# A change to a kernel

A Trainium2 kernel in Tile. Each change is traced through the code before it is run; then its result is given, and at the end why.

## The inputs

From the reference program:

~~~python
kernel_name = 'mk_prb_d1_jaxref_r4_a6d52a'
~~~

The reference program's inputs, by name, type and shape:

~~~text
L0_attn_x: float32 [1, 4096, 256]
L0_attn_Wq: float32 [256, 256]
L0_attn_bq: float32 [256]
L0_attn_Wk: float32 [256, 256]
L0_attn_bk: float32 [256]
L0_attn_Wv: float32 [256, 256]
L0_attn_bv: float32 [256]
L0_attn_Wo: float32 [256, 256]
L0_attn_bo: float32 [256]
L0_attn_gamma: float32 [256]
L0_attn_beta: float32 [256]
L0_attn_W1: float32 [256, 1024]
L0_attn_b1: float32 [1024]
L0_attn_W2: float32 [1024, 256]
L0_attn_b2: float32 [256]
L0_ffn_gate_w: float32 [8, 256]
L0_ffn_gate_b: float32 [8]
L0_ffn_up_w: float32 [8, 816, 256]
L0_ffn_up_b: float32 [8, 816]
L0_ffn_gp_w: float32 [8, 816, 256]
L0_ffn_gp_b: float32 [8, 816]
L0_ffn_down_w: float32 [8, 256, 816]
L0_ffn_down_b: float32 [8, 256]
~~~

## The kernel

This version passes the check below. Parts that the changes do not touch are left out, as marked.

~~~python
from contextlib import ExitStack
import concourse.bass as bass
import concourse.tile as tile
from concourse import mybir
from concourse.masks import make_identity
from concourse._compat import with_exitstack
F32 = mybir.dt.float32
F16 = mybir.dt.float16
I32 = mybir.dt.int32
AF = mybir.ActivationFunctionType
ALU = mybir.AluOpType
AX = mybir.AxisListType
ET = mybir.EngineType
PSUM = bass.MemoryType.PSUM
P = 128
S = 4096
D = 256
DC = D // P
H = 8
DH = D // H
WIN = 64
F1 = 1024
FC1 = F1 // P
E = 8
FE = 816
FCE = -(-FE // P)
REM = FE % P
REM_UP = P // 2
FM = FE - REM
FCM = FM // P
FCH = FCM // 2
NT = S // P
G = 512
NG = S // G
TG = G // P
B = 2 * P
TB = B // P
TILES = (2 * S - E) // P + E
PAIRS = 2 * S // B
SINGLES = TILES - PAIRS * TB
MOST = S // B
MAYBE_PAIRS = (PAIRS - 2, PAIRS - 1)
MAYBE_SINGLES = (0, 1, 2)
PAIR = [(u * TB, TB, u) for u in range(PAIRS)]
SINGLE = [(PAIRS * TB + k, 1, PAIRS + k) for k in range(SINGLES)]
UNITS = [u for u in PAIR if u[2] not in MAYBE_PAIRS]
for _n, _k in enumerate(k for k in range(SINGLES) if k not in MAYBE_SINGLES):
    UNITS.insert(4 * _n + 3, SINGLE[_k])
ALWAYS = len(UNITS)
MAYBE = [SINGLE[0], PAIR[PAIRS - 2], SINGLE[1], PAIR[PAIRS - 1], SINGLE[2]]
UNITS += MAYBE
BLOCKS = len(UNITS)
GW, UW, RW, BW = 0, DC * FM, 2 * DC * FM, 2 * DC * FM + DC * P
GU = BW + 2 * FCM + 1
DN = FCE * D
HQ = 4
AHEAD = 4
WARM = 40
EPS = 1e-5
MASKED = -1e30
LOWEST = -3e38
@with_exitstack
def block_kernel(ctx: ExitStack, tc: tile.TileContext, a: dict, out: bass.AP):
# ... lines 64 to 66 left out
    def pool(stack, name, side=left, bufs=1, **kw):
        return stack.enter_context(
            tc.tile_pool(name=name, bufs=bufs, side=side, reuse_waits="tile", **kw)
        )
# ... lines 71 to 74 left out
    dram = ctx.enter_context(tc.tile_pool(name="dram", bufs=1, space=bass.MemoryType.DRAM))
    psm = ctx.enter_context(tc.tile_pool(name="psm", bufs=7, space=PSUM))
    pso = ctx.enter_context(tc.tile_pool(name="pso", bufs=1, space=PSUM))
    xnd = dram.tile([S, D], F32, tag="xnd", name="xnd")
    x1d = dram.tile([S, D], F32, tag="x1d", name="x1d")
    done = dram.tile([TILES * P, D], F32, tag="done", name="done")
    def rows(table, at, n):
        return table[at * P : (at + n) * P, :].rearrange("(t p) d -> p t d", p=P)
    def bank(name):
        return psm.tile([P, G], F32, tag="bank", name=name)
    def halves(pb):
        return pb.rearrange("p (t n) -> p t n", t=2)
    ident = const.tile([P, P], F32, tag="ident", name="ident")
# ... lines 88 to 92 left out
    def column(name, n, where=const, queue=nc.sync):
        t = where.tile([P, n], F32, tag=name, name=name)
        queue.dma_start(out=t, in_=a[name])
        return t
    def row(name, n=D, where=const, queue=nc.sync):
        t = where.tile([P, n], F32, tag=name, name=name)
        queue.dma_start(out=t, in_=a[name].partition_broadcast(P))
        return t
    def matrix(where, name, n, chunks, queue=nc.sync):
        t = where.tile([P, chunks, n], F32, tag=name, name=name)
        queue.dma_start(out=t, in_=a[name].rearrange("(c p) n -> p c n", p=P))
        return t
    slot = const.tile([P, 2, NT], I32, tag="slot", name="slot")
    share = const.tile([P, 2, NT], F32, tag="share", name="share")
    expert = const.tile([P, BLOCKS], I32, tag="expert", name="expert")
    expert_then = const.tile([P, BLOCKS], I32, tag="expert_then", name="expert_then")
    token = const.tile([P, TILES], I32, tag="token", name="token")
    used = const.tile([P, len(MAYBE)], I32, tag="used", name="used")
    mv2 = const.tile([P, NT, 2], F32, tag="mv2", name="mv2")
    def bcast(ap, n, at):
        shape = list(ap.shape)
        shape.insert(at, n)
        return ap.unsqueeze(at).to_broadcast(shape)
    eps = const.tile([P, 1], F32, tag="eps", name="eps")
    nc.gpsimd.memset(eps, EPS)
    def root_of(mv, n, name):
        y = small.tile([P, n], F32, tag=f"y{n}", name=f"y_{name}")
        nc.scalar.activation(y, mv[:, :, 1], AF.Sqrt, bias=eps)
        return y
    def rstd_of(mv, y, n, name):
        nc.vector.reciprocal(y, y)
        yield
        t = small.tile([P, n], F32, tag=f"t{n}", name=f"t_{name}")
        nc.vector.tensor_tensor(t, y, y, ALU.mult)
        yield
        nc.vector.scalar_tensor_tensor(t, mv[:, :, 1], EPS, t, ALU.add, ALU.mult)
        yield
        nc.vector.tensor_scalar(t, t, -0.5, 1.5, ALU.mult, ALU.add)
        yield
        r = small.tile([P, n], F32, tag=f"r{n}", name=f"r_{name}")
        nc.vector.tensor_tensor(r, y, t, ALU.mult)
        yield r
    def moments(mv, x, name):
        st = small.tile([P, 6], F32, tag="st", name=f"st_{name}")
        nc.vector.bn_stats(st, x)
        nc.vector.bn_aggr(mv, st)
    def expert_of(b):
        column = UNITS[b][2]
        table = expert_then if b < 2 and gus else expert
        return table[0:1, column : column + 1]
    gus, downs = {}, {}
    other = {}
    def load_gu(b):
        e = nc.sync.value_load(expert_of(b), min_val=0, max_val=E - 1)
        w = other.get(b, wexp).tile([P, GU], F32, tag="wg", name=f"wg{b}")
        nc.sync.dma_start(
            out=w, in_=a["gate_up"][bass.ds(e, 1), :, :].rearrange("e p n -> p (e n)")
        )
        return w
    def load_down(b):
        e = nc.sync.value_load(expert_of(b), min_val=0, max_val=E - 1)
        w = other.get(b, wexp).tile([P, DN], F32, tag="wd", name=f"wd{b}")
        nc.sync.dma_start(out=w, in_=a["down"][bass.ds(e, 1), :, :].rearrange("e p n -> p (e n)"))
        return w
    att = ctx.enter_context(ExitStack())
    wqkv = pool(att, "wqkv", right)
    mask = wqkv.tile([P, 3, 2 * P], F32, tag="mask", name="mask")
    first_keys = wqkv.tile([P, P], F32, tag="first_keys", name="first_keys")
    second_keys = wqkv.tile([P, P], F32, tag="second_keys", name="second_keys")
    bqs = wqkv.tile([P, DC], F32, tag="bqs", name="bqs")
    xnT = wqkv.tile([P, DC, S + 2 * WIN], F32, tag="xnT", name="xnT")
# ... lines 164 to 167 left out
    def project(w, c, lo, n, name):
        pb = bank(f"{name}_{c}")
        for k in range(DC):
            nc.tensor.matmul(
                pb[:, 0:n],
                w[:, k, c * P : (c + 1) * P],
                xnT[:, k, lo : lo + n],
                start=(k == 0),
                stop=(k == DC - 1),
            )
        return pb
    def keys(g, c):
        list(keys_(g, c))
    def queries(g, c):
        list(queries_(g, c))
    def values(b, n, early):
        list(values_(b, n, early))
    def keys_(g, c):
        n = G if g < NG else P
        if g < NG and c == 0:
            kts[g] = kv.tile([P, DC, G + P], F32, tag="kt", name=f"kt{g}", bufs=AHEAD + 1)
        pb = project(Wk, c, g * G, n, f"k{g}")
        yield
        bias = bk[:, c : c + 1]
        if g < NG:
            nc.scalar.activation(kts[g][:, c, 0:G], pb, AF.Identity, bias=bias)
        if g > 0:
            nc.scalar.activation(kts[g - 1][:, c, G:], pb[:, 0:P], AF.Identity, bias=bias)
    def queries_(g, c):
        if c == 0:
            qts[g] = kv.tile([P, DC, G], F32, tag="qt", name=f"qt{g}", bufs=AHEAD)
        pb = project(Wq, c, WIN + g * G, G, f"q{g}")
        yield
        nc.scalar.activation(
            qts[g][:, c, :], pb, AF.Identity, bias=bqs[:, c : c + 1], scale=float(DH) ** -0.5
        )
    def values_(b, n, early):
        vt = kv.tile([P, n, D], F32, tag=f"vt{n}", name=f"vt{b}", bufs=2 * AHEAD + 2 if n == 2 else 1)
# ... lines 206 to 225 left out
            def keep(base, step, channel, m=mask[:, kind, :]):
                nc.gpsimd.affine_select(
                    out=m,
                    in_=m,
                    compare_op=ALU.is_ge,
                    fill=MASKED,
                    base=base,
                    pattern=[[step, 2 * P]],
                    channel_multiplier=channel,
                )
# ... lines 236 to 252 left out
    with ExitStack() as early:
        route = pool(early, "route")
        def cube(name, n=1):
            shape = [P, NT, E] if n == 1 else [P, n, NT, E]
            return route.tile(shape, F32, tag=name, name=name)
        def col(name, n=1):
            shape = [P, NT] if n == 1 else [P, n, NT]
            return route.tile(shape, F32, tag=name, name=name)
        warm = small.tile([P, 1], F32, tag="warm", name="warm")
        nc.scalar.activation(warm, eps, AF.Sqrt)
        def counted(name, pattern, base, channel, shape, dtype=F32):
            whole = route.tile([P] + shape, I32, tag=f"{name}_i", name=f"{name}_i")
            nc.gpsimd.iota(whole, pattern, base=base, channel_multiplier=channel)
            t = route.tile([P] + shape, dtype, tag=name, name=name)
            nc.gpsimd.tensor_copy(t, whole)
            return t
        idx = counted("idx", [[0, NT], [1, E]], -E, 0, [NT, E])
        PAD = NT // 2
        run = [
            route.tile([P, PAD + NT, E], F16, tag=f"run{k}", name=f"run{k}") for k in range(2)
# ... lines 273 to 275 left out
        below = route.tile([P, P], F16, tag="below", name="below")
        ones = route.tile([P, P], F16, tag="ones", name="ones")
# ... lines 278 to 289 left out
        ends = [
            route.tile([P, 2, E + E], F32, tag=f"ends{k}", name=f"ends{k}") for k in range(2)
# ... lines 292 to 294 left out
        QT = NT // 2
        once = {n: counted(f"once{n}", [[1, n]], 0, 0, [n], F16) for n in (P, TILES)}
        number = counted("number", [[P, NT]], -S // 2, 1, [NT], F16)
        pair_i = route.tile([P, BLOCKS + 1], I32, tag="pair_i", name="pair_i")
# ... lines 299 to 302 left out
        pair_no = route.tile([P, BLOCKS + 1], F32, tag="pair_no", name="pair_no")
# ... lines 304 to 306 left out
        with ExitStack() as ln:
            xin = pool(ln, "xin", bufs=4)
            mvs, xs, xns, roots, scales = {}, {}, {}, {}, {}
            def load(g):
                xs[g] = xin.tile([P, TG, D], F32, tag="x", name=f"x{g}")
                nc.sync.dma_start(out=xs[g], in_=rows(a["x"], g * TG, TG))
            def scaling(g):
                r = None
                for r in rstd_of(mvs[g], roots[g], TG, f"a{g}"):
                    yield
                shift = small.tile([P, TG], F32, tag="shift", name=f"shift{g}")
                nc.vector.scalar_tensor_tensor(
                    shift, mvs[g][:, :, 0], -1.0, r, ALU.mult, ALU.mult
                )
                scales[g] = (r, shift)
            def stats(g):
                pieces = scaling(g - 1) if g > 1 else iter(())
                if g < NG:
                    mvs[g] = small.tile([P, TG, 2], F32, tag="mv", name=f"mv{g}")
                    sts = small.tile([P, TG, 6], F32, tag="sts", name=f"sts{g}")
# ... lines 327 to 335 left out
            def root(g):
                roots[g] = root_of(mvs[g], TG, f"a{g}")
            def normal(g):
                r, shift = scales[g]
                xns[g] = xin.tile([P, TG, D], F32, tag="xn", name=f"xn{g}", bufs=3)
# ... lines 341 to 368 left out
            def logits(g):
# ... lines 370 to 381 left out
                lt = route.tile([P, P], F32, tag="lt", name=f"lt{g}", bufs=2)
                return lt
            def logits_by_token(g, lt):
                nc.tensor.transpose(pls[g][:, P : 2 * P], lt, ident)
            def add_bias(g):
                pl = pls.pop(g)
                nc.vector.tensor_tensor(
                    lg[:, g * TG : (g + 1) * TG, :],
                    pl[:, P : 2 * P].rearrange("p (t n) -> p t n", t=TG)[:, :, 0:E],
                    bcast(gate_b, TG, 1),
                    ALU.add,
                )
            def work():
                for g in range(AHEAD + 1):
                    for c in range(DC):
                        yield keys_(g, c)
                    if g == AHEAD:
                        break
                    for c in range(DC):
                        yield queries_(g, c)
                    if g == 0:
                        list(values_(0, 1, True))
                    for t in range(1, TG, 2):
                        yield values_(g * TG + t, 2, True)
            def deal(n):
                for _ in range(n):
                    list(next(todo))
# ... lines 409 to 465 left out
        def repeated(n):
            t = onehot.tile([P, n, QT], F16, tag=f"all{n}", name=f"all{n}", bufs=1)
            nc.gpsimd.tensor_copy(t, bcast(once[n], QT, 2))
            return t
        row_of, col_of = repeated(P), repeated(TILES)
        make_mask()
        reach = route.tile([P, 2, len(MAYBE)], F32, tag="reach", name="reach")
        for n, (first, tiles, _) in enumerate(MAYBE):
            nc.gpsimd.memset(reach[:, 0, n : n + 1], float(first))
            nc.gpsimd.memset(reach[:, 1, n : n + 1], float(TILES - (first + tiles - 1)))
        def wide(t):
            return bcast(t, E, 2)
        hots = route.tile([P, 2, NT, E], F16, tag="hots", name="hots")
        def largest(k, values):
            most = col(f"most{k}")
            nc.vector.tensor_reduce(most, values, AX.X, ALU.max)
            equal = cube("equal")
            nc.vector.tensor_tensor(equal, values, wide(most), ALU.is_equal)
            nc.vector.tensor_tensor(equal, equal, idx, ALU.mult)
            first = col("first")
            nc.vector.tensor_reduce(first, equal, AX.X, ALU.min)
            nc.vector.tensor_tensor(hots[:, k], idx, wide(first), ALU.is_equal)
            return most
# ... lines 489 to 494 left out
        step, at = 1, 0
# ... lines 496 to 516 left out
        counts = route.tile([P, 2, E], F32, tag="counts", name="counts")
        nc.vector.tensor_copy(counts, count[:, 0 : 2 * E].rearrange("p (k e) -> p k e", k=2))
        more = route.tile([P, 2, E, MOST], F32, tag="more", name="more")
# ... lines 520 to 524 left out
        odd = route.tile([P, E], F32, tag="odd", name="odd")
# ... lines 526 to 528 left out
        step, at = 1, 0
# ... lines 530 to 538 left out
        odds = route.tile([P, E + 1], F32, tag="odds", name="odds")
# ... lines 540 to 544 left out
        base = route.tile([P, E], F32, tag="base", name="base")
# ... lines 546 to 548 left out
        jump = route.tile([P, E], F32, tag="jump", name="jump")
# ... lines 550 to 561 left out
        part = route.tile([P, 2, 2, NT], I32, tag="part", name="part")
        nc.vector.tensor_scalar(part[:, 0], slot, P - 1, None, ALU.bitwise_and)
        nc.vector.tensor_scalar(part[:, 1], slot, 7, None, ALU.arith_shift_right)
        part_f = route.tile([P, 2, 2, NT], F16, tag="part_f", name="part_f")
# ... lines 566 to 568 left out
        def ended(name, numbers, n, ends_at):
            t = route.tile([P, n, E - 1], F32, tag=name, name=name)
            nc.vector.tensor_tensor(
                t, bcast(numbers, E - 1, 2), bcast(ends_at, n, 1), ALU.is_ge
            )
            return t
        def experts():
            expert_f = route.tile([P, BLOCKS], F32, tag="expert_f", name="expert_f")
            of_odd = route.tile([P, SINGLES], F32, tag="of_odd", name="of_odd")
            paired = route.tile([P, SINGLES], F32, tag="paired", name="paired")
# ... lines 579 to 600 left out
        for n in range(4):
            k, q = n // 2, slice(n % 2 * QT, (n % 2 + 1) * QT)
            in_row = onehot.tile([P, P, QT], F16, tag="in_row", name=f"in_row{n}")
# ... lines 604 to 607 left out
            in_col = onehot.tile([P, TILES, QT], F16, tag="in_col", name=f"in_col{n}")
# ... lines 609 to 630 left out
        for made in todo:
            list(made)
        paired_tiles = route.tile([P, 1], F32, tag="paired_tiles", name="paired_tiles")
        nc.vector.tensor_scalar(paired_tiles, pairs_to[:, E - 1 :], float(TB), None, ALU.mult)
        taken = route.tile([P, 2, len(MAYBE)], F32, tag="taken", name="taken")
# ... lines 636 to 651 left out
    def own(b, tag, shape, **kw):
        where = he
        if b >= ALWAYS:
            where, tag, kw = late, f"{tag}{b}", {}
        return where.tile(shape, F32, tag=tag, name=f"{tag}_{b}", **kw)
    def gather(b):
        x = own(b, "xs", [P, UNITS[b][1] if b >= ALWAYS else TB, D], bufs=3)
        at, n, _ = UNITS[b]
        for t in range(n):
            i = at + t
            nc.gpsimd.indirect_dma_start(
                out=x[:, t, :],
                out_offset=None,
                in_=xnd,
                in_offset=bass.IndirectOffsetOnAxis(ap=token[:, i : i + 1], axis=0),
            )
        return x
    def turned(b, x):
        pt = halves(bank(f"pts{b}"))
        n = UNITS[b][1]
        for c in range(DC):
            for t in range(n):
                nc.tensor.transpose(
                    pt[:, c, t * P : (t + 1) * P], x[:, t, c * P : (c + 1) * P], ident
                )
        xT = own(b, "xsT", [P, DC, n * P if b >= ALWAYS else B])
        nc.scalar.copy(xT[:, :, 0 : n * P], pt[:, :, 0 : n * P])
        return xT[:, :, 0 : n * P]
    def chunk_of(f, w, xT, hT, pb, gs):
        for k, at in enumerate((GW, UW)):
            for c in range(DC):
# ... lines 683 to 694 left out
        )
    def rest_of(w, xT, hT, pb, gs):
        for c in range(DC):
            lo = RW + c * P
# ... lines 699 to 701 left out
        g, u, at = slice(0, REM), slice(REM_UP, REM_UP + REM), BW + 2 * FCM
        nc.scalar.activation(gs[u, :], pb[g, 0, :], AF.Identity, bias=w[g, at : at + 1])
        for t in range(hT.shape[2] // P):
            to, cols = (u if t else g), slice(t * P, (t + 1) * P)
            nc.vector.scalar_tensor_tensor(
                hT[to, FCM, cols], pb[u, 0, cols], w[u, at : at + 1], gs[u, cols], ALU.add, ALU.mult
            )
    def glu(b, f, w, xT, hT):
        n = UNITS[b][1] * P
        pb = halves(bank(f"gu{b}_{f}"))[:, :, 0:n]
        gs = he.tile([P, B], F32, tag="gs", name=f"gs{b}_{f}", bufs=3)[:, 0:n]
        chunk_of(f, w, xT, hT, pb, gs)
    def glu_rest(b, w, xT, hT):
        n = UNITS[b][1] * P
        pb = halves(bank(f"gr{b}"))[:, :, 0:n]
        gs = he.tile([P, B], F32, tag="gs", name=f"gr{b}", bufs=3)[:, 0:n]
        rest_of(w, xT, hT, pb, gs)
    def silu(hT, lo, hi, on=slice(0, P)):
        nc.scalar.activation(hT[on, lo:hi, :], hT[on, lo:hi, :], AF.Silu)
    def silu_rest(hT):
        for t in range(hT.shape[2] // P):
            silu(hT[:, :, t * P : (t + 1) * P], FCM, FCE, slice(t * REM_UP, t * REM_UP + REM))
    def results_rest(pds, w, hT):
        for t, pd in enumerate(pds):
            half = slice(t * REM_UP, (t + 1) * REM_UP)
            nc.tensor.matmul(
                pd,
                hT[half, FCM, t * P : (t + 1) * P],
                w[half, FCM * D : FCE * D],
                start=True,
                stop=False,
            )
    def results(pds, w, hT):
        for t, pd in enumerate(pds):
            for f in range(FCM):
                nc.tensor.matmul(
                    pd,
                    hT[:, f, t * P : (t + 1) * P],
                    w[:, f * D : (f + 1) * D],
                    start=False,
                    stop=(f == FCM - 1),
                )
    def blocks_of_weights(w):
        return w[:, 0 : FCM * D].rearrange("p (m e h n) -> p e h m n", e=2, h=2, n=P)
    def blocks_of_hidden(hT):
        return hT[:, 0:FCM, :].rearrange("p (m e) (t n) -> p t e m n", e=2, n=P)
    def sums_of_down(b, w):
        ts = he.tile([P, 3, FCH, P], F32, tag="ts", name=f"ts{b}", bufs=1)
        t2, t3, t4 = (ts[:, k] for k in range(3))
        m = blocks_of_weights(w)
        b11, b12, b21, b22 = m[:, 0, 0], m[:, 0, 1], m[:, 1, 0], m[:, 1, 1]
        t1 = b12
        for out_, left_, right_ in ((t3, b22, b12), (t1, b12, b11), (t2, b22, t1), (t4, b21, t2)):
            nc.gpsimd.tensor_tensor(out_, left_, right_, ALU.subtract)
        return ts
    def sums_of_experts_hidden(b, hT):
        ss = he.tile([P, 2, FCH, P], F32, tag="ss", name=f"ss{b}", bufs=1)
        s1, s2 = (ss[:, k] for k in range(2))
        m = blocks_of_hidden(hT)
        a11, a12, a21, a22 = m[:, 0, 0], m[:, 0, 1], m[:, 1, 0], m[:, 1, 1]
        nc.vector.tensor_tensor(s1, a21, a22, ALU.add)
        nc.vector.tensor_tensor(s2, s1, a11, ALU.subtract)
        nc.vector.tensor_tensor(a21, a11, a21, ALU.subtract)
        return ss
    def results_of_pair(b, pds, w, hT, ss, ts):
        n, m = blocks_of_hidden(hT), blocks_of_weights(w)
        c1, c2 = slice(0, P), slice(P, D)
        def product(to, left, right, start=False, stop=True):
            for f in range(FCH):
                nc.tensor.matmul(
                    to,
                    left[:, f, :],
                    right[:, f, :],
                    start=(start and f == 0),
                    stop=(stop and f == FCH - 1),
                )
        shared = bank(f"sh{b}").rearrange("p (k n) -> p k n", n=P)
        product(pds[0][:, c1], n[:, 0, 1], m[:, 1, 0], stop=False)
        nc.vector.tensor_tensor(n[:, 0, 1], n[:, 0, 1], ss[:, 1], ALU.subtract)
        product(pds[1][:, c1], n[:, 1, 1], ts[:, 2])
        product(shared[:, 0], n[:, 0, 0], m[:, 0, 0], True)
        product(shared[:, 1], ss[:, 1], ts[:, 0], True)
        product(shared[:, 2], n[:, 1, 0], ts[:, 1], True)
        product(shared[:, 3], ss[:, 0], m[:, 0, 1], True)
        product(pds[0][:, c2], n[:, 0, 1], m[:, 1, 1])
        return shared
    def summed_of_pair(y, pds, shared):
        q = y.rearrange("p t (h n) -> p (t h) n", n=P)
        nc.scalar.copy(q, shared)
        yield
        nc.vector.tensor_tensor(q[:, 1], q[:, 0], q[:, 1], ALU.add)
        nc.vector.tensor_tensor(q[:, 2], q[:, 1], q[:, 2], ALU.add)
        both = q.rearrange("p (t h) n -> p h t n", h=2)
        nc.vector.tensor_tensor(both[:, 1], q[:, 1:3], bcast(q[:, 3], 2, 1), ALU.add)
        for t, pd in enumerate(pds):
            nc.vector.tensor_tensor(y[:, t, :], pd, y[:, t, :], ALU.add)
    def summed(y, pds):
        for t, pd in enumerate(pds):
            nc.vector.tensor_copy(y[:, t, :], pd)
    def down_rest(b, w, hT):
        pds = [bank(f"pe{b}_{t}")[:, 0:D] for t in range(UNITS[b][1])]
        results_rest(pds, w, hT)
        return pds
    def down(b, pds, w, hT, sums=(None, None)):
        at, n, _ = UNITS[b]
        y = he.tile([P, TB, D], F32, tag="y", name=f"y{b}")[:, 0:n, :]
        if sums[0]:
            shared = results_of_pair(b, pds, w, hT, *sums)
            yield from summed_of_pair(y, pds, shared)
        else:
            results(pds, w, hT)
            yield
            summed(y, pds)
        nc.sync.dma_start(out=rows(done, at, n), in_=y)
    def whole(b, w, wd, xT, hT, banks, gss, y):
        _, n, _ = UNITS[b]
        n_in = n * P
        for k, f in enumerate([FCM] + list(range(FCM))):
            pb = halves(banks[k % 3])[:, :, 0:n_in]
            gs = gss[k % 3][:, 0:n_in]
            if f == FCM:
                rest_of(w, xT, hT, pb, gs)
            else:
                chunk_of(f, w, xT, hT, pb, gs)
            if f == FCM:
                silu_rest(hT)
            elif f % 2:
                silu(hT, f - 1, f + 1)
        pds = [banks[k][:, 0:D] for k in (3, 1)[:n]]
        results_rest(pds, wd, hT)
        results(pds, wd, hT)
        summed(y, pds)
    def scores(i, hq):
        g = i // TG
        ps = [halves(bank(f"ps{i}_{hq}_{hh}")) for hh in range(HQ)]
        for j in range(2):
            lo = (i + j) % TG * P
            for hh in range(HQ):
                r = slice(hh * DH, (hh + 1) * DH)
                nc.tensor.matmul(
                    ps[hh][:, j, :],
                    qts[g][r, hq, lo : lo + P],
                    kts[g][r, hq, lo : lo + 2 * P],
                    start=True,
                    stop=True,
                )
        kinds = 0 if i == 0 else 1, 2 if i == NT - 2 else 1
        pr = sp.tile([P, HQ, 2, 2 * P], F32, tag="pr", name=f"pr{i}_{hq}", bufs=1)
        nm = sp.tile([P, 2, HQ], F32, tag="nm", name=f"nm{i}_{hq}")
        sums = sp.tile([P, 2, HQ], F32, tag="sums", name=f"sums{i}_{hq}")
        for hh in range(HQ):
            for j in range(2):
                nc.vector.tensor_tensor_reduce(
                    out=pr[:, hh, j, :],
                    in0=ps[hh][:, j, :],
                    in1=mask[:, kinds[j], :],
                    scale=-1.0,
                    scalar=-LOWEST,
                    op0=ALU.add,
                    op1=ALU.min,
                    accum_out=nm[:, j, hh : hh + 1],
                )
        return pr, nm, sums
    def exps(pr, nm, sums, lo, hi):
        for n in range(lo, hi):
            hh, j = n // 2, n % 2
            nc.scalar.activation(
                pr[:, hh, j, :],
                pr[:, hh, j, :],
                AF.Exp,
                bias=nm[:, j, hh : hh + 1],
                scale=-1.0,
                accum_out=sums[:, j, hh : hh + 1],
            )
    def merge(pr, hh):
        first, second = pr[:, hh, :, 0:P], pr[:, hh, :, P:]
        nc.gpsimd.tensor_tensor(first, first, second, ALU.add)
        nc.gpsimd.tensor_tensor(second, second, bcast(ident, 2, 1), ALU.mult)
    def apart(i, hq):
        xd = sp.tile([P, 2, P], F32, tag="xd", name=f"xd{i}_{hq}", bufs=1)
        of = slice(hq * P, (hq + 1) * P)
        for j in range(2):
            nc.gpsimd.tensor_tensor(
                xd[:, j, :], vts[i + j + 1][:, of], vts[i + j][:, of], ALU.subtract
            )
        return xd
    def scale(i, hq, pr, sums):
        rec = sp.tile([P, 2, HQ], F32, tag="rec", name=f"rec{i}_{hq}")
        nc.vector.reciprocal(rec, sums)
        first = pr[:, :, :, 0:P]
        nc.vector.tensor_tensor(
            first, first, bcast(rec.rearrange("p j h -> p h j"), P, 3), ALU.mult
        )
        return rec
    def scale_rest(i, hq, pr, rec, xd):
        same = sp.tile([P, 2, HQ], F32, tag="same", name=f"same{i}_{hq}")
        nc.vector.tensor_reduce(
            same.rearrange("p j h -> p h j"), pr[:, :, :, P:], AX.X, ALU.add
        )
        nc.vector.tensor_tensor(same, same, rec, ALU.mult)
        xh = xd.rearrange("p j (h d) -> p j h d", h=HQ)
        nc.gpsimd.tensor_tensor(xh, xh, bcast(same, DH, 3), ALU.mult)
    def flip(i, hq, j, pr):
        pb = bank(f"pT{i}_{hq}_{j}")
        for hh in range(HQ):
            nc.tensor.transpose(pb[:, hh * P : (hh + 1) * P], pr[:, hh, j, 0:P], ident)
        prT = [pr[:, :, j, k * P : (k + 1) * P] for k in range(2)]
        for t, m in zip(prT, (first_keys, second_keys)):
            nc.vector.tensor_tensor(
                t, pb.rearrange("p (h q) -> p h q", h=HQ), bcast(m, HQ, 1), ALU.mult
            )
        return prT
    def flip_rest(i, hq, xd):
        pb = halves(bank(f"pX{i}_{hq}"))
        for j in range(2):
            nc.tensor.transpose(pb[:, j, 0:P], xd[:, j, :], ident)
        added = sp.tile([P, 2, P], F32, tag="added", name=f"added{i}_{hq}", bufs=1)
        nc.scalar.activation(added, pb[:, :, 0:P], AF.Identity, bias=bv[:, hq : hq + 1])
        return added
    def weigh(i, hq, j, prT, po):
        for k in range(2):
            for hh in range(HQ):
                h = hq * HQ + hh
                nc.tensor.matmul(
                    po[hh * DH : (hh + 1) * DH, j, hq, :],
                    vts[i + j + k][:, h * DH : (h + 1) * DH],
                    prT[k][:, hh, :],
                    start=(k == 0),
                    stop=(k == 1),
                )
    def outputs(i, hq, po, oT, added):
        nc.vector.tensor_tensor(oT[:, :, hq, :], po[:, :, hq, :], added, ALU.add)
    def residual_load(i):
        res = sp.tile([P, 2, D], F32, tag="res", name=f"res{i}")
        nc.sync.dma_start(out=res, in_=rows(xnd, i, 2))
        return res
    def residual(i, res):
        nc.gpsimd.tensor_tensor(res, res, bcast(bo, 2, 1), ALU.add)
    def closing(i, oT, res):
        pw = halves(bank(f"wo{i}"))
        for j in range(2):
            for c in range(DC):
                nc.tensor.matmul(
                    pw[:, j, :], oT[:, j, c, :], Wo[:, c, :], start=(c == 0), stop=(c == DC - 1)
                )
        nc.vector.tensor_tensor(res, pw, res, ALU.add)
        for j in range(2):
            moments(mv2[:, i + j, :], res[:, j, :], f"b{i + j}")
        nc.sync.dma_start(out=rows(x1d, i, 2), in_=res)
    def second_loads(g):
        acc = accp.tile([P, TG, D], F32, tag="acc", name=f"acc{g}")
        x2 = accp.tile([P, TG, D], F32, tag="x2", name=f"x2_{g}", bufs=2)
        nc.sync.dma_start(out=x2, in_=rows(x1d, g * TG, TG))
        nc.sync.dma_start(out=acc, in_=rows(a["x"], g * TG, TG))
        return acc, x2
    def second_norm(g, x2):
        for t in range(TG):
            i = g * TG + t
            nc.scalar.activation(
                x2[:, t, :],
                x2[:, t, :],
                AF.Identity,
                bias=shift2[:, i : i + 1],
                scale=r2[:, i : i + 1],
            )
    def second_base(g, acc, x2):
        scaled = accp.tile([P, TG, D], F32, tag="scaled", name=f"scaled{g}", bufs=1)
        nc.vector.tensor_tensor(acc, acc, bcast(beta_b2, TG, 1), ALU.add)
        nc.vector.tensor_tensor(scaled, x2, bcast(gamma, TG, 1), ALU.mult)
        nc.vector.tensor_tensor(acc, acc, scaled, ALU.add)
    def turned2(g, x2):
        x2T = turns.tile([P, DC, G], F32, tag="x2T", name=f"x2T{g}")
        for c in range(DC):
            pt = bank(f"pt2_{g}_{c}")
            for t in range(TG):
                nc.tensor.transpose(
                    pt[:, t * P : (t + 1) * P], x2[:, t, c * P : (c + 1) * P], ident
                )
            nc.scalar.activation(
                x2T[:, c, :], pt, AF.Identity, bias=beta_c[:, c : c + 1], scale=gamma_c[:, c : c + 1]
            )
        return x2T
    def hidden(g, x2T):
        hT = hf.tile([P, FC1, G], F32, tag="hf", name=f"hf{g}")
# ... lines 986 to 997 left out
    FH = FC1 // 2
    F_LO, F_HI = slice(0, FH), slice(FH, FC1)
    C1, C2 = slice(0, P), slice(P, D)
    def sums_of_weights():
        b11, b12, b21, b22 = W2[:, F_LO, C1], W2[:, F_LO, C2], W2[:, F_HI, C1], W2[:, F_HI, C2]
        t1, t2, t3, t4 = (V2[:, k] for k in range(4))
        for out_, left_, right_ in ((t1, b12, b11), (t2, b22, t1), (t3, b22, b12), (t4, b21, t2)):
            nc.gpsimd.tensor_tensor(out_, left_, right_, ALU.subtract)
    def sums_of_hidden(g, hT):
        v = hf.tile([P, 4, FH, B], F32, tag="hv", name=f"hv{g}")
        a11, a12, a21, a22 = hT[:, F_LO, 0:B], hT[:, F_HI, 0:B], hT[:, F_LO, B:], hT[:, F_HI, B:]
        s1, s2, s3, s4 = (v[:, k] for k in range(4))
        nc.vector.tensor_tensor(s1, a21, a22, ALU.add)
        nc.vector.tensor_tensor(s2, s1, a11, ALU.subtract)
        yield v
        nc.vector.tensor_tensor(s3, a11, a21, ALU.subtract)
        nc.vector.tensor_tensor(s4, a12, s2, ALU.subtract)
        yield
        return v
    def picked(g):
        ys = []
        for i in range(g * TG, (g + 1) * TG):
            for k in range(2):
                y = got.tile([P, D], F32, tag="got", name=f"got{i}_{k}")
                nc.gpsimd.indirect_dma_start(
                    out=y,
                    out_offset=None,
                    in_=done,
                    in_offset=bass.IndirectOffsetOnAxis(ap=slot[:, k, i : i + 1], axis=0),
                )
                ys.append(y)
        return ys
    def combined(g, acc, ys):
        for n, y in enumerate(ys):
            t, k = n // 2, n % 2
            i = g * TG + t
            nc.vector.scalar_tensor_tensor(
                acc[:, t, :], y, share[:, k, i : i + 1], acc[:, t, :], ALU.mult, ALU.add
            )
    def second(g, acc, hT, v):
        t1, t2 = slice(0, 2), slice(2, 4)
        u = hf.tile([P, 2, P], F32, tag="u", name=f"u{g}")
        def product(n, left, right):
            pb = bank(f"s{g}_{n}").rearrange("p (t n) -> p t n", n=P)[:, 0:2]
            for t in range(2):
                for f in range(FH):
                    nc.tensor.matmul(
                        pb[:, t, :],
                        left[:, f, t * P : (t + 1) * P],
                        right[:, f, :],
                        start=(f == 0),
                        stop=(f == FH - 1),
                    )
            return pb
        def add(t, cols, pb):
            nc.vector.tensor_tensor(acc[:, t, cols], pb, acc[:, t, cols], ALU.add)
        p1 = product(1, hT[:, F_LO, 0:B], W2[:, F_LO, C1])
        nc.scalar.copy(u, p1)
        add(t1, C1, u)
        yield
        p2 = product(2, hT[:, F_HI, 0:B], W2[:, F_HI, C1])
        add(t1, C1, p2)
        yield
        p6 = product(6, v[:, 1], V2[:, 1])
        nc.vector.tensor_tensor(u, p6, u, ALU.add)
        add(t1, C2, u)
        yield
        p5 = product(5, v[:, 0], V2[:, 0])
        add(t1, C2, p5)
        add(t2, C2, p5)
        yield
        p7 = product(7, v[:, 2], V2[:, 2])
        nc.vector.tensor_tensor(u, p7, u, ALU.add)
        add(t2, C1, u)
        add(t2, C2, u)
        yield
        p3 = product(3, v[:, 3], W2[:, F_HI, C2])
        add(t1, C2, p3)
        yield
        p4 = product(4, hT[:, F_HI, B:], V2[:, 3])
        add(t2, C1, p4)
        yield
    def store(g, t, n, acc):
        nc.sync.dma_start(out=rows(out, g * TG + t, n), in_=acc[:, t : t + n, :])
    xs = {0: gather(0)}
    res = {0: residual_load(0)}
    nc.gpsimd.tensor_copy(expert_then, expert)
    downs[0], gus[1] = load_down(0), load_gu(1)
    xs[1] = gather(1)
    hTs = [he.tile([P, FCE, B], F32, tag=f"hT{k}", name=f"hT{k}", bufs=1) for k in range(2)]
    def not_of_rest():
        for hT in hTs:
            nc.gpsimd.tensor_tensor(
                hT[:, FCM, :],
                ident[:, REM : REM + 1].to_broadcast([P, B]),
                ident[:, REM_UP + REM : REM_UP + REM + 1].to_broadcast([P, B]),
                ALU.add,
            )
    xT = {}
    pos, oTs = {}, {}
    x2s = {}
    STEPS = NT
    flags = {}
    late_done = ctx.enter_context(ExitStack())
    def load_unit(b):
        if b < BLOCKS:
            with tc.If(flags[b] > 0):
                gus[b], downs[b] = load_gu(b), load_down(b)
    for b in range(ALWAYS):
        i, hq = b // 2 * 2, b % 2
        attends = b < STEPS
        hT = hTs[b % 2][:, :, 0 : UNITS[b][1] * P]
        def chunk(f):
            glu(b, f, gus[b], xT[b], hT)
        if 0 < b < ALWAYS - 2:
            xs[b + 2] = gather(b + 2)
        before = hTs[(b - 1) % 2][:, :, 0 : UNITS[b - 1][1] * P]
        if b == 0:
            xT[0] = turned(0, xs.pop(0))
        if attends:
            pr, nm, sums = scores(i, hq)
            xd = apart(i, hq)
        ts = ss = None
        if 0 < b < STEPS and UNITS[b - 1][1] > 1:
            ts = sums_of_down(b - 1, downs[b - 1])
        if 0 < b < STEPS:
            pds = down_rest(b - 1, downs[b - 1], before)
        if attends:
            exps(pr, nm, sums, 0, 3)
# ... lines 1127 to 1129 left out
        chunk(0)
        if b >= STEPS:
            pds = down_rest(b - 1, downs[b - 1], before)
            list(down(b - 1, pds, downs.pop(b - 1), before))
        if attends:
            exps(pr, nm, sums, 3, 6)
# ... lines 1136 to 1143 left out
        if hq == 0 and i - 2 in res:
            closing(i - 2, oTs.pop(i - 2), res.pop(i - 2))
            if i < STEPS:
                res[i] = residual_load(i)
                residual(i, res[i])
        made = iter(())
        if 0 < b < STEPS:
            made = down(b - 1, pds, downs.pop(b - 1), before, (ss, ts))
            next(made)
        if attends:
            rec = scale(i, hq, pr, sums)
            list(made)
            scale_rest(i, hq, pr, rec, xd)
        if b == 0:
            residual(0, res[0])
            xs[2] = gather(2)
        if b == STEPS:
            att.close()
            wf = pool(ctx, "wf", right)
            accp = pool(ctx, "accp", right, bufs=4)
            V2 = wf.tile([P, 4, FC1 // 2, P], F32, tag="V2", name="V2")
            W1, W2 = matrix(wf, "W1", F1, DC), matrix(wf, "W2", D, FC1)
            b1 = column("b1", FC1, wf)
            gamma, beta, b2 = (row(n, D, wf) for n in ("gamma", "beta", "b2"))
            gamma_c, beta_c = column("gamma_c", DC, wf), column("beta_c", DC, wf)
            beta_b2 = wf.tile([P, D], F32, tag="beta_b2", name="beta_b2")
            shift2 = wf.tile([P, NT], F32, tag="shift2", name="shift2")
            turns = pool(ctx, "turns", right, bufs=2)
            late = pool(late_done, "late", right)
            other.update({n: late for n in range(ALWAYS, BLOCKS, 3)})
            load_unit(ALWAYS)
            for n in range(ALWAYS, BLOCKS):
                xs[n] = gather(n)
            x2s = {n: second_loads(n) for n in range(2)}
        if b == STEPS + 1:
            sums_of_weights()
            *_, r2 = rstd_of(mv2, root_of(mv2, NT, "b"), NT, "b")
            nc.vector.scalar_tensor_tensor(shift2, mv2[:, :, 0], -1.0, r2, ALU.mult, ALU.mult)
            nc.vector.tensor_tensor(beta_b2, beta, b2, ALU.add)
        if b == ALWAYS - 1:
            load_unit(ALWAYS + 1)
        if b + 1 < ALWAYS:
            downs[b + 1] = load_down(b + 1)
        if b + 1 < ALWAYS:
            xT[b + 1] = turned(b + 1, xs.pop(b + 1))
        else:
            for n in range(ALWAYS, BLOCKS):
                xT[n] = turned(n, xs[n])
            for n in range(2):
                second_norm(n, x2s[n][1])
        g = b // TG
        if attends and g + AHEAD <= NG:
            ahead = g + AHEAD
# ... lines 1197 to 1207 left out
        if attends:
            if hq == 0:
                pos[i] = pso.tile([P, 2, DC, P], F32, tag="po", name=f"po{i}")
                oTs[i] = sp.tile([P, 2, DC, P], F32, tag="oT", name=f"oT{i}", bufs=1)
# ... lines 1212 to 1222 left out
        if attends:
            added = flip_rest(i, hq, xd)
        n = b - (ALWAYS - len(MAYBE))
        if n >= 0:
            flags[ALWAYS + n] = nc.values_load(used[0:1, n : n + 1], min_val=0, max_val=1)
        glu_rest(b, gus[b], xT[b], hT)
        silu(hT, 2, 4)
        silu_rest(hT)
        chunk(5)
        silu(hT, 4, FCM)
        if attends:
            for j, prT in enumerate((prT0, prT1)):
                weigh(i, hq, j, prT, pos[i])
            outputs(i, hq, pos[i], oTs[i], added)
        if b + 2 < ALWAYS:
            gus[b + 2] = load_gu(b + 2)
    x2Ts = {n: turned2(n, x2s[n][1]) for n in range(2)}
    for b in range(ALWAYS, BLOCKS):
        nc.gpsimd.memset(xs[b], 0.0)
    last = hTs[(ALWAYS - 1) % 2][:, :, 0 : UNITS[ALWAYS - 1][1] * P]
    pds = down_rest(ALWAYS - 1, downs[ALWAYS - 1], last)
    list(down(ALWAYS - 1, pds, downs.pop(ALWAYS - 1), last))
    load_unit(ALWAYS + 2)
    for b in range(ALWAYS, BLOCKS):
        at, n, _ = UNITS[b]
        banks = [bank(f"whole{b}_{k}") for k in range(4)]
        gss = [he.tile([P, B], F32, tag="gs", name=f"gs{b}_{k}", bufs=3) for k in range(3)]
        with tc.If(flags[b] > 0):
            whole(b, gus[b], downs[b], xT[b], hTs[b % 2][:, :, 0 : n * P], banks, gss, xs[b])
        load_unit(b + 3)
        nc.sync.dma_start(out=rows(done, at, n), in_=xs.pop(b))
    late_done.close()
    experts_done.close()
    hf = pool(ctx, "hf", right, bufs=2)
    got = pool(ctx, "got", right, bufs=8)
    second_base(0, *x2s[0])
    last = None
    def some(steps, n):
        for _ in range(n):
            next(steps, None)
    for g in range(NG):
        if g + 2 < NG:
            x2s[g + 2] = second_loads(g + 2)
        hT = hidden(g, x2Ts.pop(g))
        if g + 1 < NG:
            second_base(g + 1, *x2s[g + 1])
        if g > 0:
            acc = x2s.pop(g - 1)[0]
            combined(g - 1, acc, ys)
        if 0 < g < NG - 1:
            x2Ts[g + 1] = turned2(g + 1, x2s[g + 1][1])
        if g + 2 < NG:
            second_norm(g + 2, x2s[g + 2][1])
        ys = picked(g)
        outs = second(g - 1, acc, *last) if g > 0 else iter(())
        some(outs, 2)
        sums = sums_of_hidden(g, hT)
        last = hT, next(sums)
        some(outs, 2)
        some(sums, 1)
        some(outs, 3)
        if g > 0:
            store(g - 1, 0, TG, acc)
    acc = x2s.pop(NG - 1)[0]
    combined(NG - 1, acc, ys)
    outs = second(NG - 1, acc, *last)
    some(outs, 6)
    store(NG - 1, 0, 2, acc)
    some(outs, 1)
    store(NG - 1, 2, 2, acc)
def kernel(**inputs):
    import numpy as np
    import concourse.bacc as bacc
    from concourse.bass_utils import run_bass_kernel_spmd
    v = {k.replace("L0_attn_", "").replace("L0_ffn_", ""): np.asarray(x) for k, x in inputs.items()}
    def chunks(b, n):
        b = b.reshape(-1, n)
        b = np.pad(b, ((0, 0), (0, -n % P)))
        return b.reshape(-1, P).T
    def rows(m, n):
        m = np.pad(m, ((0, 0), (0, -m.shape[1] % P), (0, 0)))
        return m.reshape(E, -1, P, n).transpose(0, 2, 1, 3).reshape(E, P, -1)
    def rest(up, gate, behind=0.0):
        m = np.zeros((E, P, up.shape[-1]), np.float32)
        m[:, :REM] = gate[:, FM:]
        m[:, REM_UP : REM_UP + REM] = up[:, FM:]
        m[:, REM] = m[:, REM_UP + REM] = behind
        return m
    gate_up = np.concatenate(
        [
            rows(v["gp_w"][:, :FM].transpose(0, 2, 1), FM),
            rows(v["up_w"][:, :FM].transpose(0, 2, 1), FM),
            rows(rest(v["up_w"], v["gp_w"]).transpose(0, 2, 1), P),
            rows(v["gp_b"][:, :FM, None], 1),
            rows(v["up_b"][:, :FM, None], 1),
            rest(v["up_b"][:, :, None], v["gp_b"][:, :, None]),
        ],
        axis=2,
    )
    down = v["down_w"].transpose(0, 2, 1)
    down = np.concatenate(
        [
            rows(down[:, :FM], D),
            rest(down, down, v["down_b"]),
        ],
        axis=2,
    )
    laid = {
# ... lines 1331 to 1341 left out
        "gamma": v["gamma"],
        "beta": v["beta"],
        "gamma_c": chunks(v["gamma"], D),
        "beta_c": chunks(v["beta"], D),
        "b1": chunks(v["b1"], F1),
        "b2": v["b2"],
        "gate_w": np.pad(v["gate_w"].T, ((0, 0), (0, P // TG - E))),
        "gate_b": v["gate_b"],
        "gate_up": gate_up,
        "down": down,
    }
    nc = bacc.Bacc("TRN2", target_bir_lowering=False, num_devices=1)
    arrays, args = {}, {}
    for name, x in laid.items():
        x = np.ascontiguousarray(x)
        arrays[f"in_{name}"] = x
        args[name] = nc.dram_tensor(
            f"in_{name}", x.shape, mybir.dt.from_np(x.dtype), kind="ExternalInput"
        ).ap()
    out = nc.dram_tensor("out_0", (S, D), F32, kind="ExternalOutput").ap()
    with tile.TileContext(nc) as tc:
        block_kernel(tc, args, out)
    r = run_bass_kernel_spmd(nc, [arrays], core_ids=[0])
    return r.results[0]["out_0"].reshape(1, S, D)
~~~

## The check

Each version is built for the chip and then run in the instruction-level simulator with its race detector on. The run must end, and the outputs must be finite and agree with the reference within bounds. A version can fail by a data race, a semaphore race, a deadlock, NaN or inf, wrong values, a read of memory that it has not written, or a refusal by the build. The simulator fills memory that was never written with NaN and refuses most reads of bytes that still belong to an earlier tile. Tile gives a tile its slot at its first write; tiles of one tag take their slots in the order in which the code first writes them, while other ready work may be reordered; a deadlock over slots is found when the kernel is built.

## Change 1, to the kernel above

~~~diff
--- before.py
+++ after.py
@@ -813,7 +813,9 @@
             yield
             summed(y, pds)
         nc.sync.dma_start(out=rows(done, at, n), in_=y)
-    def whole(b, w, wd, xT, hT, banks, gss, y):
+    def whole_results(b, banks):
+        return [banks[k][:, 0:D] for k in (3, 1)[: UNITS[b][1]]]
+    def whole(b, w, wd, xT, hT, banks, gss):
         _, n, _ = UNITS[b]
         n_in = n * P
         for k, f in enumerate([FCM] + list(range(FCM))):
@@ -827,10 +829,15 @@
                 silu_rest(hT)
             elif f % 2:
                 silu(hT, f - 1, f + 1)
-        pds = [banks[k][:, 0:D] for k in (3, 1)[:n]]
+        pds = whole_results(b, banks)
         results_rest(pds, wd, hT)
         results(pds, wd, hT)
-        summed(y, pds)
+    def emptied(b, banks, y):
+        at, n, _ = UNITS[b]
+        with tc.If(flags[b] > 0):
+            summed(y, whole_results(b, banks))
+        nc.sync.dma_start(out=rows(done, at, n), in_=y)
+        yield
     def scores(i, hq):
         g = i // TG
         ps = [halves(bank(f"ps{i}_{hq}_{hh}")) for hh in range(HQ)]
@@ -948,12 +955,17 @@
         for j in range(2):
             moments(mv2[:, i + j, :], res[:, j, :], f"b{i + j}")
         nc.sync.dma_start(out=rows(x1d, i, 2), in_=res)
-    def second_loads(g):
-        acc = accp.tile([P, TG, D], F32, tag="acc", name=f"acc{g}")
+    def second_rows(g):
         x2 = accp.tile([P, TG, D], F32, tag="x2", name=f"x2_{g}", bufs=2)
         nc.sync.dma_start(out=x2, in_=rows(x1d, g * TG, TG))
+        return x2
+    def second_inputs(g):
+        acc = accp.tile([P, TG, D], F32, tag="acc", name=f"acc{g}")
         nc.sync.dma_start(out=acc, in_=rows(a["x"], g * TG, TG))
-        return acc, x2
+        return acc
+    def second_loads(g):
+        x2 = second_rows(g)
+        return second_inputs(g), x2
     def second_norm(g, x2):
         for t in range(TG):
             i = g * TG + t
@@ -1081,9 +1093,9 @@
         nc.sync.dma_start(out=rows(out, g * TG + t, n), in_=acc[:, t : t + n, :])
     xs = {0: gather(0)}
     res = {0: residual_load(0)}
+    xs[1] = gather(1)
     nc.gpsimd.tensor_copy(expert_then, expert)
     downs[0], gus[1] = load_down(0), load_gu(1)
-    xs[1] = gather(1)
     hTs = [he.tile([P, FCE, B], F32, tag=f"hT{k}", name=f"hT{k}", bufs=1) for k in range(2)]
     def not_of_rest():
         for hT in hTs:
@@ -1114,6 +1126,12 @@
         before = hTs[(b - 1) % 2][:, :, 0 : UNITS[b - 1][1] * P]
         if b == 0:
             xT[0] = turned(0, xs.pop(0))
+        if b == STEPS + 1:
+            *_, r2 = rstd_of(mv2, root_of(mv2, NT, "b"), NT, "b")
+            nc.vector.scalar_tensor_tensor(shift2, mv2[:, :, 0], -1.0, r2, ALU.mult, ALU.mult)
+            nc.vector.tensor_tensor(beta_b2, beta, b2, ALU.add)
+            for n in range(2):
+                second_norm(n, x2s[n][1])
         if attends:
             pr, nm, sums = scores(i, hq)
             xd = apart(i, hq)
@@ -1162,6 +1180,7 @@
             wf = pool(ctx, "wf", right)
             accp = pool(ctx, "accp", right, bufs=4)
             V2 = wf.tile([P, 4, FC1 // 2, P], F32, tag="V2", name="V2")
+            x2s = {n: second_rows(n) for n in range(2)}
             W1, W2 = matrix(wf, "W1", F1, DC), matrix(wf, "W2", D, FC1)
             b1 = column("b1", FC1, wf)
             gamma, beta, b2 = (row(n, D, wf) for n in ("gamma", "beta", "b2"))
@@ -1174,12 +1193,9 @@
             load_unit(ALWAYS)
             for n in range(ALWAYS, BLOCKS):
                 xs[n] = gather(n)
-            x2s = {n: second_loads(n) for n in range(2)}
+            x2s = {n: (second_inputs(n), x2) for n, x2 in x2s.items()}
         if b == STEPS + 1:
             sums_of_weights()
-            *_, r2 = rstd_of(mv2, root_of(mv2, NT, "b"), NT, "b")
-            nc.vector.scalar_tensor_tensor(shift2, mv2[:, :, 0], -1.0, r2, ALU.mult, ALU.mult)
-            nc.vector.tensor_tensor(beta_b2, beta, b2, ALU.add)
         if b == ALWAYS - 1:
             load_unit(ALWAYS + 1)
         if b + 1 < ALWAYS:
@@ -1189,8 +1205,6 @@
         else:
             for n in range(ALWAYS, BLOCKS):
                 xT[n] = turned(n, xs[n])
-            for n in range(2):
-                second_norm(n, x2s[n][1])
         g = b // TG
         if attends and g + AHEAD <= NG:
             ahead = g + AHEAD
@@ -1241,16 +1255,19 @@
         nc.gpsimd.memset(xs[b], 0.0)
     last = hTs[(ALWAYS - 1) % 2][:, :, 0 : UNITS[ALWAYS - 1][1] * P]
     pds = down_rest(ALWAYS - 1, downs[ALWAYS - 1], last)
-    list(down(ALWAYS - 1, pds, downs.pop(ALWAYS - 1), last))
+    made = down(ALWAYS - 1, pds, downs.pop(ALWAYS - 1), last)
+    next(made)
     load_unit(ALWAYS + 2)
     for b in range(ALWAYS, BLOCKS):
         at, n, _ = UNITS[b]
         banks = [bank(f"whole{b}_{k}") for k in range(4)]
         gss = [he.tile([P, B], F32, tag="gs", name=f"gs{b}_{k}", bufs=3) for k in range(3)]
         with tc.If(flags[b] > 0):
-            whole(b, gus[b], downs[b], xT[b], hTs[b % 2][:, :, 0 : n * P], banks, gss, xs[b])
+            whole(b, gus[b], downs[b], xT[b], hTs[b % 2][:, :, 0 : n * P], banks, gss)
+        list(made)
+        made = emptied(b, banks, xs.pop(b))
         load_unit(b + 3)
-        nc.sync.dma_start(out=rows(done, at, n), in_=xs.pop(b))
+    list(made)
     late_done.close()
     experts_done.close()
     hf = pool(ctx, "hf", right, bufs=2)
~~~

### Trace

1. The diff, hunk by hunk.
- Hunk 1: `whole_results` returns `banks[3]` (and `banks[1]` for a pair), columns `0:D`. `whole` loses `y`.
- Hunk 2: `summed` leaves `whole`. The new generator `emptied` reads those PSUM tiles in a second `tc.If(flags[b] > 0)`, then stores `y` to `done`.
- Hunk 3: `second_loads` splits into `second_rows` (tag `x2`, bufs 2, reads `x1d`) and `second_inputs` (tag `acc`, bufs 4).
- Hunk 4: `gather(1)` moves ahead of the `expert_then` copy on GpSimd.
- Hunk 5: `r2`, `shift2`, `beta_b2` and `second_norm(0..1)` move to the top of trip `STEPS + 1`.
- Hunks 6 and 7: the `x2` loads move ahead of the weight loads and the `acc` loads stay. The old `r2` block goes.
- Hunk 8: the old `second_norm` calls go.
- Hunk 9: the evacuation of each unit's `bank` tiles (pool `psm`, bufs 7) is traced after the `If` of the next unit.

2. Counts. `TILES` = (8192 − 8) // 128 + 8 = 71, `PAIRS` = 32, `SINGLES` = 7. `UNITS` holds 30 pairs and singles 3 to 6, so `ALWAYS` = 34, `BLOCKS` = 39 and `STEPS` = 32. The singles are inserted at 3, 7, 11 and 15, so unit 33 is a pair. Units 34 to 38 have 1, 2, 1, 2, 1 tiles.

3. Hunk 4. Does `gather(1)` depend on the copy? It reads `token` and `xnd` and writes an `xs` tile (bufs 3). The copy touches only `expert` and `expert_then`. The two instructions share no bytes.

4. Hunks 3, 6 and 7. Is `x1d` complete before the `x2` loads? At b = 32, i = 32 and hq = 0, so `closing(30, ...)` stores the last rows earlier in that trip than `if b == STEPS`. The loads cover tiles 0 to 7 of a tracked DRAM tile. Two `x2` tiles fill bufs 2 and two `acc` tiles take two of four slots. `second_loads` still returns `(acc, x2)`, and the rebuilt `x2s` has that form. Nothing is open here.

5. Hunks 5 and 8. At the top of b = 33, every operand needs an earlier writer.
- `mv2` was finished by `closing(30)` at b = 32.
- `beta`, `b2`, `shift2` and `beta_b2` were made at b = 32.
- `x2s[n][1]` is the `x2` tile.
- `second_norm` runs once, since b = 33 occurs once and the old call, also at b = 33, is removed.
- `turned2` reads `x2` after the loop.

The Sqrt now sits elsewhere among the ScalarE work. The Trainium skill, "ScalarE: Activation LUTs", says that the compiler places a table load before each activation that needs one, so only time changes.

6. Hunk 9, before the loop. `down_rest(33)` writes `pe33_0` and `pe33_1`. `down` has `sums[0]` None, so `next(made)` runs `results(pds, w, hT)` and stops at `yield`. Two `bank` slots stay held until `summed`.

7. Trips of the late loop, with slots of tag `bank` counted. `tc.If` schedules its body as one unit. Inside it `whole` first writes `banks[0]`, `[1]`, `[2]` (k = 0, 1, 2), then `banks[3]` in `results_rest`.
- b = 34: held 2 (`pe33`), new 4, total 6. `list(made)` then frees `pe33`.
- b = 35: `emptied(34)` has not run. Certainly held is `whole34_3`, which gives 5.
- b = 36: certainly held are `whole35_3` and `whole35_1`, which gives 6.
- b = 37: 5. b = 38: 6.

Could all four banks of the previous unit still be held, giving 8 against 7? `whole34_0` to `whole34_2` have their last access inside the `If` of unit 34, and a tile's release depends on its accessors only. They are free after that block. The passing code bears this out. It also needs 4 banks per trip from 7 slots, so release between successive `If` blocks already works. The peak is 6.

8. Is there a cycle through trace order? `emptied(34)` is traced after the `If` of unit 35 and needs only `whole34_3` and `xs[34]`. The `If` of unit 35 needs four slots, and six are free without `emptied(34)`. Should `whole35_3` be preferred on the slot of `whole34_3`? Slots come from the free pool, and that slot is not in it. In strict rotation over 7, `whole35_3` is the fourth tile after `whole34_3`, and the slot 7 tiles back is `whole34_0`. For b = 36 the tiles 7 back are `whole34_1`, `whole34_2`, `whole34_3` and `whole35_0`. `emptied(34)` is traced before that `If`, and `whole35_0` ended in its own block. For b = 35 the tiles 7 back from `whole35_0..3` are the bank before `pe33_0`, then `pe33_0`, `pe33_1` and `whole34_0`, all evacuated by the end of trip b = 34. For b = 34 they are four banks older than `pe33_0`. No wait points forward.

9. Do the results survive the delay? `whole35_1` serves as a gate/up bank at k = 1 and 4, then `results_rest` writes it with `start=True`. The next unit writes other tiles, and two live PSUM tiles never share a bank. The Trainium skill, "PSUM — Partial Sum Buffer", says that a first matmul clears bits in its own bank only, so the finished sums are untouched. VectorE reads `whole34_3` while TensorE may write other banks, which is no collision.

10. A skipped unit. With `flags[b]` = 0, the banks are never written, and `emptied` tests the same `flags[b]`, so they are never read. The store sends `xs[b]`, which `nc.gpsimd.memset(xs[b], 0.0)` zeroed. `flags[b]` already feeds two `If` blocks, in `load_unit` and around `whole`, and a third use reads the same value. With the flag at 1, `summed` writes `y[:, t, :]` for t < n, and `own` gave `xs[b]` exactly n tiles.

11. SBUF tags around the delay.
- `y33` (tag `y`) is first written in `summed`, and no other `y` tile follows it.
- `downs[33]` and `last` are last read in `results`, before `load_unit(36)`.
- `load_unit(b + 3)` needs the `wg` and `wd` slots of unit b, last read in `whole(b)`, which is traced before it. Units 34 and 37 use `late`.
- `hTs[b % 2]` is written and read within each `If`.

12. The end. `emptied` has its whole body before `yield`, so each `list(made)` traces it: units 34 to 37 inside the loop, and unit 38 by the final `list(made)`, before `late_done.close()`. All stores to `done` precede `picked`, which reads the tracked tile `done`. The bodies of `chunk_of`, `rest_of` and `hidden` are partly left out and the diff does not touch them.

13. Weighing. The moved normalisation and loads have their writers ahead of them. The riskiest new access is `summed(y, whole_results(b, banks))`, a PSUM read in one conditional block of a tile written in another, with four more banks taken in between. The matching `with tc.If(flags[b] > 0)` closes the unwritten read, and `bufs=7` against a peak of 6 closes the slot question. The remaining risk is a slot deadlock at build time, should banks be held longer across `If` blocks than their accessors imply. The forecast is a pass.

Verdict before the run: it passes the check (chance of passing: 77 in 100).

### Result

The version passed the check. It also gave the right result on a Trainium2 chip.

## Why change 1 passed

A near version read memory that it had not written, or went out of bounds:

~~~text
RuntimeError: Attempt to read data for psum tensor whole34_3_8999 (id: 710) accessed memory that's potentially conflicting with
  - pt2_1_0_8944 (line 84, id: 703)
~~~

From that version to this one:

~~~diff
--- before.py
+++ after.py
@@ -835,5 +835,6 @@
     def emptied(b, banks, y):
         at, n, _ = UNITS[b]
-        summed(y, whole_results(b, banks))
+        with tc.If(flags[b] > 0):
+            summed(y, whole_results(b, banks))
         nc.sync.dma_start(out=rows(done, at, n), in_=y)
         yield
@@ -1251,4 +1252,6 @@
             gus[b + 2] = load_gu(b + 2)
     x2Ts = {n: turned2(n, x2s[n][1]) for n in range(2)}
+    for b in range(ALWAYS, BLOCKS):
+        nc.gpsimd.memset(xs[b], 0.0)
     last = hTs[(ALWAYS - 1) % 2][:, :, 0 : UNITS[ALWAYS - 1][1] * P]
     pds = down_rest(ALWAYS - 1, downs[ALWAYS - 1], last)
~~~

The weakest place is the evacuation that the change moves out of `whole`. In the kernel before the change, `summed(y, pds)` stood inside the `tc.If(flags[b] > 0)` around `whole`, so a skipped unit neither wrote nor read its banks. `emptied` reads the banks later, outside that block, and the line that keeps it right is its own `with tc.If(flags[b] > 0):`.

The rule comes from the code and the check: a bank written only under a flag may be read only under that flag, and the simulator refuses most reads of bytes that still belong to an earlier tile.

The near version calls `summed(y, whole_results(b, banks))` unguarded. Its message names `whole34_3_8999`, which is `banks[3]` of unit 34, the only result bank of that single unit, against `pt2_1_0_8944`, a bank of `turned2`. This indicates that unit 34 was skipped, `results_rest` never wrote the tile, and the slot still held transposed rows of `x2`.

The second difference is `nc.gpsimd.memset(xs[b], 0.0)`. With the guard, a skipped unit leaves `xs[b]` untouched by `summed`, so the memset makes the store to `done` send zeros instead of the gathered rows. No run of the guard without the memset is shown.

The trace in hindsight. Step 10 decided it: "`emptied` tests the same `flags[b]`, so they are never read", which is the read that the near version's message names. Recounted: `TILES` 71, `ALWAYS` 34, `BLOCKS` 39, and 6, 5, 6, 5, 6 banks for units 34 to 38.

Step 7 assumed that a bank is released once its last accessor inside an `If` block ends, and step 8 argued from a rotation over 7 slots that no printed line states. The rotation was a guess about the builder. The pass settles the doubt of step 13: the build found no slot deadlock. Step 7 took the bank writes of `chunk_of` and `rest_of` from partly left-out lines.

To carry over. When a PSUM evacuation is moved out of the `tc.If` block whose matmuls write the bank, check that the moved read stands under the same flag, and that the tile stored afterwards has a writer on the skipped path. Count the bank slots held across the next block against the pool's `bufs`.
